# A change to a kernel

A Trainium2 kernel in Tile for eight cores. Each change is traced through the code before it is run; then its result is given, and at the end why.

## The inputs

From the reference program:

~~~python
kernel_name = 'mk_seq_preln_d1_jaxref_r8_87dfdf'
~~~

The reference program's inputs, by name, type and shape, before any split over the cores:

~~~text
L0_attn_x: bfloat16 [4, 1024, 128]
L0_attn_ln_gamma: bfloat16 [128]
L0_attn_ln_beta: bfloat16 [128]
L0_attn_w_qkv: bfloat16 [128, 3072]
L0_attn_w_out: bfloat16 [1024, 128]
L0_attn_b_out: bfloat16 [128]
L0_ffn_w_gate: bfloat16 [352, 128]
L0_ffn_w_up: bfloat16 [352, 128]
L0_ffn_w_down: bfloat16 [128, 352]
~~~

## The kernel

This version passes the check below.

~~~python
import numpy as np
import concourse.bass as bass
import concourse.tile as tile
from concourse import mybir
from concourse.masks import make_identity
F32 = mybir.dt.float32
BF = mybir.dt.bfloat16
I32 = mybir.dt.int32
F16 = mybir.dt.float16
R = mybir.dt.float32r
SHIFT = 4.0
RL_MIN = 1e-5
RL_MAX = 20.0
ALU = mybir.AluOpType
ACT = mybir.ActivationFunctionType
AX = mybir.AxisListType
EPS = 1e-5
MAGIC = 1.5 * 2.0**22
BIAS = 1.0 - 2.0**-22
def input_shard_spec():
    return {}
def _rope_table():
    inv_freq = 1.0 / 10000.0 ** (np.arange(0, 64, 2, dtype=np.float64) / 64)
    tab = np.zeros((2, 128, 2, 512), np.float32)
    for half in range(2):
        pos = np.zeros(512)
        for j in range(4):
            pos[j * 128 : (j + 1) * 128] = half * 512 + 4 * np.arange(128) + j
        for part in range(128):
            ang = pos * inv_freq[part % 32]
            tab[half, part, 0] = np.cos(ang)
            tab[half, part, 1] = np.sin(ang) * (-1.0 if (part // 32) % 2 == 0 else 1.0)
    return tab.astype(np.float16)
def _rsqrt(nc, pool, var, n, tag):
    y = pool.tile([128, n], F32, name=f"rs_y_{tag}")
    a = pool.tile([128, n], F32, name=f"rs_a_{tag}")
    h = pool.tile([128, n], F32, name=f"rs_h_{tag}")
    nc.vector.tensor_scalar(y[:].bitcast(I32), var.bitcast(I32), -0.5, 1597463007.0, ALU.mult, ALU.add)
    nc.vector.tensor_scalar(h[:], var, -0.5, None, ALU.mult)
    yield "op"
    for _ in range(2):
        if n == 1:
            nc.vector.scalar_tensor_tensor(a[:], y[:], h[:], y[:], ALU.mult, ALU.mult)
        else:
            nc.vector.tensor_tensor(a[:], y[:], y[:], ALU.mult)
            yield "op"
            nc.vector.tensor_tensor(a[:], a[:], h[:], ALU.mult)
        yield "op"
        nc.vector.scalar_tensor_tensor(y[:], a[:], 1.5, y[:], ALU.add, ALU.mult)
        yield "op"
    return y
def _quant(nc, pool, src, dst, n, tag, eng=None, half=False, rest=("op",)):
    eng = eng or nc.vector
    c = 0.5 if half else 1.0
    nb = n // 16
    v3 = lambda ap: ap.rearrange("p (b k) -> p b k", k=16)
    am = pool.tile([128, nb], F32, name=f"q_am_{tag}")
    s = pool.tile([128, nb], F32, name=f"q_s_{tag}")
    sb = pool.tile([128, nb], F32, name=f"q_sb_{tag}")
    inv = pool.tile([128, nb], F32, name=f"q_i_{tag}")
    v = pool.tile([128, n], F32, name=f"q_v_{tag}")
    m = pool.tile([128, n], F32, name=f"q_m_{tag}")
    nc.vector.tensor_reduce(am[:], v3(src), AX.X, ALU.max, apply_absolute_value=True)
    yield "op"
    nc.vector.tensor_scalar(sb[:], am[:], 1.0 / (6.0 * BIAS), 1e-12 / (c * BIAS), ALU.mult, ALU.max)
    nc.gpsimd.tensor_scalar(s[:], am[:], c / 6.0, 1e-12, ALU.mult, ALU.max)
    yield "op"
    nc.vector.reciprocal(inv[:], sb[:])
    yield "op"
    bc = lambda t: t[:].unsqueeze(2).to_broadcast([128, nb, 16])
    eng.tensor_tensor(v3(v[:]), v3(src), bc(inv), ALU.mult)
    yield from rest
    nc.vector.tensor_scalar(m[:].bitcast(I32), v[:].bitcast(I32), 0x7F800000, None, ALU.bitwise_and)
    yield "op"
    nc.vector.tensor_scalar(m[:], m[:], 1.0, MAGIC, ALU.max, ALU.mult)
    yield "op"
    eng.tensor_tensor(v[:], v[:], m[:], ALU.add)
    yield from rest
    eng.tensor_tensor(v[:], v[:], m[:], ALU.subtract)
    yield from rest
    eng.tensor_tensor(v3(dst), v3(v[:]), bc(s), ALU.mult)
    yield from rest
def kernel(tc, ins, outs):
    nc = tc.nc
    x = ins["L0_attn_x"]
    wqkv = ins["L0_attn_w_qkv"]
    wout = ins["L0_attn_w_out"]
    out = outs[0]
    tab_d = nc.inline_tensor(_rope_table(), name="rope_tab")
    from contextlib import ExitStack
    with ExitStack() as es:
        cst = es.enter_context(tc.sbuf_pool(name="cst", bufs=1))
        wk = es.enter_context(tc.sbuf_pool(name="wk", bufs=2))
        ptp = es.enter_context(tc.sbuf_pool(name="ptp", bufs=6))
        fk = es.enter_context(tc.sbuf_pool(name="fk", bufs=3))
        psS = es.enter_context(tc.psum_pool(name="psS", bufs=2))
        psO = es.enter_context(tc.psum_pool(name="psO", bufs=1))
        psM = es.enter_context(tc.psum_pool(name="psM", bufs=2))
        nc.scalar.preload_act_table(ACT.Exp)
        pid = nc.sync.partition_id()
        hh = nc.sync.snap(pid % 2)
        bat = nc.sync.snap(pid // 2)
        oh = 1 - hh
        xr = x[:, :, :].rearrange("b (h p j) d -> b h p (j d)", h=2, p=128, j=4)
        xin = [cst.tile([128, 512], BF, name=f"xin{b}") for b in range(2)]
        tab = [cst.tile([128, 2, 512], F16, name=f"tab{b}") for b in range(2)]
        wsb = cst.tile([128, 3, 512], BF, name="wsb")
        wo = cst.tile([128, 4, 128], BF, name="wo")
        gam = cst.tile([128, 1], BF, name="gam")
        bet = cst.tile([128, 1], BF, name="bet")
        bo = cst.tile([1, 128], BF, name="bo")
        fw = cst.tile([128, 1120], BF, name="fw")
        nc.sync.dma_start(
            out=xin[0][:], in_=xr[bass.ds(bat, 1), bass.ds(oh, 1)].rearrange("o q p f -> p (o q f)")
        )
        wv4 = wqkv[:, :].rearrange("k (t h c) -> k t h c", t=3, h=2)
        nc.sync.dma_start(
            out=wsb[:], in_=wv4[:, :, bass.ds(hh, 1), :].rearrange("k t o c -> k t (o c)")
        )
        nc.sync.dma_start(out=tab[0][:], in_=tab_d[bass.ds(oh, 1)].rearrange("o p t f -> p (o t) f"))
        nc.sync.dma_start(
            out=xin[1][:], in_=xr[bass.ds(bat, 1), bass.ds(hh, 1)].rearrange("o q p f -> p (o q f)")
        )
        nc.sync.dma_start(out=tab[1][:], in_=tab_d[bass.ds(hh, 1)].rearrange("o p t f -> p (o t) f"))
        nc.sync.dma_start(
            out=wo[:],
            in_=wout[:, :].rearrange("(h c p) n -> p h c n", h=2, p=128)[:, bass.ds(hh, 1)].rearrange(
                "p o c n -> p (o c) n"
            ),
        )
        nc.scalar.dma_start(out=gam[:], in_=ins["L0_attn_ln_gamma"][:].unsqueeze(1))
        nc.scalar.dma_start(out=bet[:], in_=ins["L0_attn_ln_beta"][:].unsqueeze(1))
        ident = cst.tile([128, 128], F32, name="ident")
        make_identity(nc, ident[:])
        shift = cst.tile([128, 1], F32, name="shift")
        nc.gpsimd.memset(shift[:], -SHIFT)
        vaug = cst.tile([128, 8, 8, 65], F16, name="vaug")
        nc.gpsimd.memset(vaug[:, :, :, 64:65], 1.0)
        nc.gpsimd.memset(fw[96:128, :], 0.0)
        ones1 = cst.tile([1, 128], BF, name="ones1")
        nc.gpsimd.memset(ones1[:], 1.0)
        nc.sync.dma_start(out=bo[:], in_=ins["L0_attn_b_out"][:].unsqueeze(0))
        for i, nm in enumerate(("L0_ffn_w_gate", "L0_ffn_w_up")):
            w = ins[nm]
            base = i * 384
            nc.sync.dma_start(
                out=fw[:, base : base + 256].rearrange("p (c k) -> p c k", c=2),
                in_=w[0:256, :].rearrange("(c p) k -> p c k", p=128),
            )
            nc.sync.dma_start(out=fw[0:96, base + 256 : base + 384], in_=w[256:352, :])
        nc.sync.dma_start(out=fw[:, 768:1120], in_=ins["L0_ffn_w_down"][:, :])
        wr = cst.tile([128, 5, 512], R, name="wr")
        wor = cst.tile([128, 4, 128], R, name="wor")
        gamf = cst.tile([128, 2], F32, name="gamf")
        xnT = [cst.tile([128, 512], R, name=f"xnT{b}") for b in range(2)]
        def run(g):
            while True:
                try:
                    next(g)
                except StopIteration as e:
                    return e.value
        def ln_block(b):
            st = wk.tile([128, 4, 6], F32, name="ln_st")
            mv = wk.tile([128, 4, 2], F32, name="ln_mv")
            vv = wk.tile([128, 4], F32, name="ln_vv")
            for j in range(4):
                nc.vector.bn_stats(st[:, j], xin[b][:, j * 128 : (j + 1) * 128])
                yield "op"
            for j in range(4):
                nc.vector.bn_aggr(mv[:, j], st[:, j])
                yield "op"
            nc.vector.tensor_scalar(vv[:], mv[:, :, 1], 1.0 + EPS, EPS * EPS, ALU.mult, ALU.add)
            yield "op"
            rs = yield from _rsqrt(nc, wk, vv[:], 4, "ln")
            xh = wk.tile([128, 512], F32, name="xh")
            for j in range(4):
                nc.vector.tensor_scalar(
                    xh[:, j * 128 : (j + 1) * 128],
                    xin[b][:, j * 128 : (j + 1) * 128],
                    mv[:, j, 0:1],
                    rs[:, j : j + 1],
                    ALU.subtract,
                    ALU.mult,
                )
                yield "op"
            tp = psM.tile([128, 512], F32, name="m")
            for j in range(4):
                nc.tensor.transpose(tp[:, j * 128 : (j + 1) * 128], xh[:, j * 128 : (j + 1) * 128], ident[:])
            nc.vector.tensor_scalar(xnT[b][:], tp[:], gamf[:, 0:1], gamf[:, 1:2], ALU.mult, ALU.add)
        qT = [[cst.tile([128, 512], F16, name=f"qT{p}{b}") for b in range(2)] for p in range(4)]
        kT = [[cst.tile([128, 512], F16, name=f"kT{p}{b}") for b in range(2)] for p in range(4)]
        def rope(t, p, b, eng):
            dst = (qT if t == 0 else kT)[p][b]
            pa = psM.tile([128, 512], F32, name="m")
            nc.tensor.matmul(pa[:], wr[:, t, p * 128 : (p + 1) * 128], xnT[b][:], start=True, stop=True)
            pb = psM.tile([128, 512], F32, name="m")
            nc.tensor.matmul(pb[:], wr[:, 3 + t, p * 128 : (p + 1) * 128], xnT[b][:], start=True, stop=True)
            m1 = wk.tile([128, 512], F16, name="rp1")
            m2 = wk.tile([128, 512], F16, name="rp2")
            nc.vector.tensor_tensor(m1[:], pa[:], tab[b][:, 0], ALU.mult)
            yield "step"
            nc.vector.tensor_tensor(m2[:], pb[:], tab[b][:, 1], ALU.mult)
            eng.tensor_tensor(dst[:], m1[:], m2[:], ALU.add)
            yield "step"
        def vproj(kt, on_act=False):
            b, j = divmod(kt, 4)
            pv = psM.tile([128, 512], F32, name="m")
            nc.tensor.matmul(pv[:], xnT[b][:, j * 128 : (j + 1) * 128], wr[:, 2], start=True, stop=True)
            src = pv[:].rearrange("p (h d) -> p h d", d=64)
            if on_act:
                nc.scalar.copy(vaug[:, kt, :, 0:64], src)
            else:
                nc.vector.tensor_copy(vaug[:, kt, :, 0:64], src)
        rl_all = cst.tile([128, 64], F32, name="rl_all")
        ve_all = cst.tile([128, 4], F32, name="ve_all")
        rl_n = [0]
        send0 = cst.tile([128, 512], F32, name="send0")
        every0 = cst.tile([128, 8, 512], F32, name="every0")
        part = cst.tile([128, 512], F32, name="part")
        res = [cst.tile([128, 128], BF, name=f"res{q}") for q in range(4)]
        every = [cst.tile([128, 8, 128], BF, name=f"every{q+1}") for q in range(4)]
        wqT = cst.tile([128, 2, 352], R, name="wqT")
        wdT = cst.tile([128, 3, 128], R, name="wdT")
        xb = cst.tile([128, 512], F32, name="xb")
        on0 = cst.tile([128, 4, 4, 128], F32, name="on0")
        oT0 = cst.tile([128, 4, 4, 128], R, name="oT0")
        fq = cst.tile([128, 1120], F32, name="fq")
        def wconv(t):
            wsv = wsb[:, t].rearrange("p (h two f) -> p h two f", two=2, f=32)
            wrv = wr[:, 3 + t].rearrange("p (h two f) -> p h two f", two=2, f=32)
            nc.gpsimd.tensor_copy(wrv[:, :, 0], wsv[:, :, 1])
            nc.gpsimd.tensor_copy(wrv[:, :, 1], wsv[:, :, 0])
        G, V = nc.gpsimd, nc.vector
        def wtrans(i):
            tp = psM.tile([128, 384], F32, name="m")
            for c in range(3):
                w = 128 if (c < 2 or i < 2) else 96
                nc.tensor.transpose(
                    tp[0:w, c * 128 : (c + 1) * 128],
                    fq[:, i * 384 + c * 128 : i * 384 + c * 128 + w],
                    ident[:],
                )
            if i < 2:
                nc.vector.tensor_copy(wqT[:, i], tp[:, 0:352])
            else:
                nc.vector.tensor_copy(wdT[:, 0:2].rearrange("p c f -> p (c f)"), tp[:, 0:256])
                nc.vector.tensor_copy(wdT[0:96, 2], tp[0:96, 256:384])
        def norm(o, dst):
            rl = rl_all[:, rl_n[0] : rl_n[0] + 4]
            rl_n[0] += 4
            nc.vector.reciprocal(rl, o[:, :, 64])
            nc.vector.tensor_tensor(dst, o[:, :, 0:64], rl.unsqueeze(2).to_broadcast([128, 4, 64]), ALU.mult)
        def otr0(p):
            tp = psM.tile([128, 512], F32, name="m")
            for qt in range(4):
                nc.tensor.transpose(tp[:, qt * 128 : (qt + 1) * 128], on0[:, p, qt], ident[:])
            nc.vector.tensor_copy(oT0[:, p].rearrange("p q f -> p (q f)"), tp[:])
        def oproj0():
            po = psM.tile([128, 512], F32, name="m")
            for qt in range(4):
                for p in range(4):
                    nc.tensor.matmul(
                        po[:, qt * 128 : (qt + 1) * 128], oT0[:, p, qt], wor[:, p], start=(p == 0), stop=(p == 3)
                    )
            nc.vector.tensor_copy(send0[:], po[:])
        def exchange0():
            inc = cc.remote_dma_broadcast_einops(
                every0[:], send0[:], remote_sem=cc.sems[0], repeat="R p f -> S p R f"
            )
            cc.wait_inc(cc.sems[0], inc, acquire=[every0[:]])
            nc.sync.dma_start(
                out=part[:],
                in_=every0[:]
                .rearrange("p (b h) f -> p b h f", h=2)[:, bass.ds(bat, 1), bass.ds(oh, 1), :]
                .rearrange("p o q f -> p (o q f)"),
            )
        def emit_S(st):
            s = psS.tile([128, 2, 512], F32, name="s")
            if st[0] == 0:
                _, p, kt = st
                for h in range(2):
                    hs = slice(h * 64, h * 64 + 64)
                    nc.tensor.matmul(
                        s[:, h],
                        kT[p][kt // 4][hs, (kt % 4) * 128 : (kt % 4 + 1) * 128],
                        qT[p][0][hs, :],
                        start=True,
                        stop=True,
                    )
            else:
                _, qt, p, k4 = st
                for kk in range(4):
                    for h in range(2):
                        hs = slice(h * 64, h * 64 + 64)
                        nc.tensor.matmul(
                            s[:, h, kk * 128 : (kk + 1) * 128],
                            kT[p][k4][hs, kk * 128 : (kk + 1) * 128],
                            qT[p][1][hs, qt * 128 : (qt + 1) * 128],
                            start=True,
                            stop=True,
                        )
            return s
        cur = {}
        def emit_PV(st, pt):
            if st[0] == 0:
                _, p, kt = st
                if kt == 0:
                    cur["oa"] = [psO.tile([128, 4, 65], F32, name=f"o{i}") for i in range(2)]
                oa = cur["oa"]
                for qt in range(4):
                    for h in range(2):
                        nc.tensor.matmul(
                            oa[qt // 2][:, (qt % 2) * 2 + h],
                            pt[:, h, qt * 128 : (qt + 1) * 128],
                            vaug[:, kt, 2 * p + h],
                            start=(kt == 0 and qt % 2 == 0 and h == 0),
                            stop=(kt == 7),
                            skip_group_check=True,
                        )
                if kt == 7:
                    for i in range(2):
                        norm(oa[i], on0[:, p, 2 * i : 2 * i + 2].rearrange("p q (h d) -> p (q h) d", d=64))
                    gens.append(block0_out(p))
            else:
                _, qt, p, k4 = st
                pp = p % 2
                if pp == 0 and k4 == 0:
                    cur["o"] = psO.tile([128, 4, 65], F32, name=f"o{p // 2}")
                if p == 0 and k4 == 0:
                    cur["on"] = wk.tile([128, 8, 64], F32, name="on")
                o, on = cur["o"], cur["on"]
                for kk in range(4):
                    for h in range(2):
                        nc.tensor.matmul(
                            o[:, pp * 2 + h],
                            pt[:, h, kk * 128 : (kk + 1) * 128],
                            vaug[:, k4 * 4 + kk, 2 * p + h],
                            start=(pp == 0 and k4 == 0 and kk == 0 and h == 0),
                            stop=(k4 == 1 and kk == 3),
                            skip_group_check=True,
                        )
                if pp == 1 and k4 == 1:
                    norm(o, on[:, (p // 2) * 4 : (p // 2) * 4 + 4])
                    if p == 3:
                        gens.append(ffn(qt, on))
        def block0_out(p):
            yield "step"
            otr0(p)
            yield "step"
            if p == 3:
                oproj0()
                yield "step"
                exchange0()
                nc.gpsimd.tensor_tensor(xb[:], xin[1][:], part[:], ALU.add)
        def ffn(qt, on):
            eng = V if qt == 3 else G
            yield "step"
            tp = psM.tile([128, 512], F32, name="m")
            for p in range(4):
                nc.tensor.transpose(
                    tp[:, p * 128 : (p + 1) * 128],
                    on[:, 2 * p : 2 * p + 2].rearrange("p h d -> p (h d)"),
                    ident[:],
                )
            oT = fk.tile([128, 512], R, name="oT")
            nc.vector.tensor_copy(oT[:], tp[:])
            yield "step"
            po = psM.tile([128, 128], F32, name="m")
            nc.tensor.matmul(po[:], ones1[:], bo[:], start=True, stop=False)
            for p in range(4):
                nc.tensor.matmul(po[:], oT[:, p * 128 : (p + 1) * 128], wor[:, p], start=False, stop=(p == 3))
            x2 = fk.tile([128, 128], F32, name="x2")
            nc.vector.tensor_tensor(x2[:], po[:], xb[:, qt * 128 : (qt + 1) * 128], ALU.add)
            yield "op"
            st = fk.tile([128, 6], F32, name="f_st")
            mv = fk.tile([128, 2], F32, name="f_mv")
            ve = ve_all[:, qt : qt + 1]
            nc.vector.bn_stats(st[:], x2[:])
            yield "op"
            nc.vector.bn_aggr(mv[:], st[:])
            yield "op"
            nc.vector.tensor_scalar(ve, mv[:, 1:2], EPS, None, ALU.add)
            yield "op"
            rs = yield from _rsqrt(nc, fk, ve, 1, "f")
            z = fk.tile([128, 128], F32, name="z")
            nc.vector.tensor_scalar(z[:], x2[:], mv[:, 0:1], rs[:], ALU.subtract, ALU.mult)
            yield "op"
            zq = fk.tile([128, 128], F32, name="zq")
            yield from _quant(nc, fk, z[:], zq[:], 128, "z")
            yield "step"
            tp = psM.tile([128, 128], F32, name="m")
            nc.tensor.transpose(tp[:], zq[:], ident[:])
            zT = fk.tile([128, 128], R, name="zT")
            nc.vector.tensor_copy(zT[:], tp[:])
            yield "step"
            g = psM.tile([128, 352], F32, name="m")
            nc.tensor.matmul(g[:], zT[:], wqT[:, 0], start=True, stop=True)
            y = psM.tile([128, 352], F32, name="m")
            nc.tensor.matmul(y[:], zT[:], wqT[:, 1], start=True, stop=True)
            if qt < 3:
                yield "step"
            th = fk.tile([128, 352], F32, name="th")
            nc.scalar.activation(th[:], g[:], ACT.Tanh, scale=0.5)
            yield "step"
            h1 = fk.tile([128, 352], F32, name="h1")
            nc.vector.scalar_tensor_tensor(h1[:], th[:], 1.0, g[:], ALU.add, ALU.mult)
            yield "op"
            nc.vector.tensor_tensor(h1[:], h1[:], y[:], ALU.mult)
            yield "op"
            hq = fk.tile([128, 352], F32, name="hq")
            yield from _quant(nc, fk, h1[:], hq[:], 352, "h", eng, half=True, rest=("op",) if qt == 3 else ("step", "step"))
            yield "step"
            tp = psM.tile([128, 384], F32, name="m")
            for c in range(3):
                w = 128 if c < 2 else 96
                nc.tensor.transpose(tp[0:w, c * 128 : (c + 1) * 128], hq[:, c * 128 : c * 128 + w], ident[:])
            hT = fk.tile([128, 3, 128], R, name="hT")
            nc.vector.tensor_copy(hT[:, 0:2].rearrange("p c f -> p (c f)"), tp[:, 0:256])
            nc.vector.tensor_copy(hT[0:96, 2], tp[0:96, 256:384])
            yield "step"
            pd = psM.tile([128, 128], F32, name="m")
            for c in range(3):
                w = 128 if c < 2 else 96
                nc.tensor.matmul(pd[:], hT[0:w, c], wdT[0:w, c], start=(c == 0), stop=(c == 2))
            nc.vector.tensor_tensor(res[qt][:], pd[:], x2[:], ALU.add)
            yield "step"
            inc = cc.remote_dma_broadcast_einops(
                every[qt][:], res[qt][:], remote_sem=cc.sems[1 + qt], repeat="R p f -> S p R f"
            )
            cc.wait_inc(cc.sems[1 + qt], inc, acquire=[every[qt][:]])
            ov = out[:, :, :].rearrange("b (h p j) d -> j p (b h) d", h=2, p=128, j=4)
            nc.sync.dma_start(out=ov[qt], in_=every[qt][:])
        def background():
            for v in (4, 6):
                vproj(v)
                vproj(v + 1)
                yield "step"
            for p in range(1, 4):
                yield from rope(1, p, 0, G)
                yield from rope(0, p, 0, G)
                yield from rope(1, p, 1, G)
                if p > 1:
                    yield from rope(0, p - 2, 1, G)
                if p == 2:
                    nc.gpsimd.tensor_copy(wor[:], wo[:])
            yield from rope(0, 2, 1, G)
            yield from rope(0, 3, 1, G)
        def wquant():
            for _ in range(8):
                yield "step"
            for _ in _quant(nc, cst, fw[:], fq[:], 1120, "w", G, rest=("step",) * 4):
                yield "step"
            for i in range(3):
                wtrans(i)
                yield "step"
        gens = []
        def advance(nops):
            live = list(gens)
            for _ in range(nops):
                for g in list(live):
                    try:
                        if next(g) == "step":
                            live.remove(g)
                    except StopIteration:
                        live.remove(g)
                        gens.remove(g)
        cc = es.enter_context(
            tc.collective(
                replica_groups=[list(range(8))], shared_outs=[every0[:]] + [e[:] for e in every], sems=5
            )
        )
        ET = mybir.EngineType
        es.enter_context(tc.manual_schedule(engines={ET.PE, ET.Activation, ET.DVE, ET.Pool}))
        wz = cst.tile([128, 512], BF, name="wz")
        nc.vector.memset(wz[:], 0.0)
        def warm(k, t):
            for i in range(k):
                nc.tensor.matmul(t, wz[:, 0:128], wz[:], start=True, stop=True)
        wt = psO.tile([128, 512], F32, name="o0")
        warm(14, wt[:])
        nc.scalar.copy(wr[:, 1], wsb[:, 1])
        nc.scalar.copy(wr[:, 0], wsb[:, 0])
        nc.scalar.copy(wr[:, 2], wsb[:, 2])
        wconv(1)
        wconv(0)
        nc.vector.tensor_copy(gamf[:, 0:1], gam[:])
        nc.vector.tensor_copy(gamf[:, 1:2], bet[:])
        l1 = ln_block(1)
        for k, _ in enumerate(ln_block(0)):
            if 8 <= k < 16 and k % 2:
                next(l1)
        warm(4, wt[:])
        rk, rq = rope(1, 0, 0, V), rope(0, 0, 0, V)
        next(rk)
        vs = [psS.tile([128, 2, 512], F32, name="s") for _ in range(2)]
        for kt in range(4):
            nc.tensor.matmul(
                vs[kt // 2][:, kt % 2], xnT[0][:, kt * 128 : (kt + 1) * 128], wr[:, 2], start=True, stop=True
            )
        for i in range(2):
            nc.scalar.copy(
                vaug[:, 2 * i : 2 * i + 2, :, 0:64], vs[i][:].rearrange("p k (h d) -> p k h d", d=64)
            )
        for _ in range(3):
            next(l1)
        next(rk)
        for _ in range(2):
            next(l1)
        next(rq)
        for _ in range(2):
            next(l1)
        next(rq)
        steps = [(0, p, kt) for p in range(4) for kt in range(8)]
        steps += [(1, qt, p, k4) for qt in range(4) for p in range(4) for k4 in range(2)]
        n = len(steps)
        S = {0: emit_S(steps[0]), 1: emit_S(steps[1])}
        run(l1)
        run(rope(1, 0, 1, V))
        gens.append(background())
        gens.append(wquant())
        P = {}
        for i in range(n):
            P[i] = ptp.tile([128, 2, 512], F16, name="pt")
            nc.scalar.activation(P[i][:], S.pop(i)[:], ACT.Exp, scale=0.125, bias=-SHIFT)
            if i:
                emit_PV(steps[i - 1], P.pop(i - 1))
            advance(5)
            if i + 2 < n:
                S[i + 2] = emit_S(steps[i + 2])
        emit_PV(steps[n - 1], P.pop(n - 1))
        while gens:
            advance(1000)
~~~

## The check

Each version is built for the chip and then run in the instruction-level simulator with its race detector on. The run must end, and the outputs must be finite and agree with the reference within bounds. A version can fail by a data race, a semaphore race, a deadlock, NaN or inf, wrong values, a read of memory that it has not written, or a refusal by the build. The simulator fills memory that was never written with NaN and refuses most reads of bytes that still belong to an earlier tile. Tile gives a tile its slot at its first write; tiles of one tag take their slots in the order in which the code first writes them, while other ready work may be reordered; a deadlock over slots is found when the kernel is built.

## Change 1, to the kernel above

~~~diff
--- before.py
+++ after.py
@@ -327,7 +327,7 @@
                 if pp == 0 and k4 == 0:
                     cur["o"] = psO.tile([128, 4, 65], F32, name=f"o{p // 2}")
                 if p == 0 and k4 == 0:
-                    cur["on"] = wk.tile([128, 8, 64], F32, name="on")
+                    cur["on"] = fk.tile([128, 8, 64], F32, name="on")
                 o, on = cur["o"], cur["on"]
                 for kk in range(4):
                     for h in range(2):
@@ -353,8 +353,9 @@
                 exchange0()
                 nc.gpsimd.tensor_tensor(xb[:], xin[1][:], part[:], ALU.add)
         def ffn(qt, on):
-            eng = V if qt == 3 else G
-            yield "step"
+            eng = G if qt < 2 else V
+            for _ in range(6 if qt == 0 else 2 if qt == 1 else 1):
+                yield "step"
             tp = psM.tile([128, 512], F32, name="m")
             for p in range(4):
                 nc.tensor.transpose(
@@ -397,7 +398,7 @@
             nc.tensor.matmul(g[:], zT[:], wqT[:, 0], start=True, stop=True)
             y = psM.tile([128, 352], F32, name="m")
             nc.tensor.matmul(y[:], zT[:], wqT[:, 1], start=True, stop=True)
-            if qt < 3:
+            if qt < 2:
                 yield "step"
             th = fk.tile([128, 352], F32, name="th")
             nc.scalar.activation(th[:], g[:], ACT.Tanh, scale=0.5)
@@ -408,7 +409,7 @@
             nc.vector.tensor_tensor(h1[:], h1[:], y[:], ALU.mult)
             yield "op"
             hq = fk.tile([128, 352], F32, name="hq")
-            yield from _quant(nc, fk, h1[:], hq[:], 352, "h", eng, half=True, rest=("op",) if qt == 3 else ("step", "step"))
+            yield from _quant(nc, fk, h1[:], hq[:], 352, "h", eng, half=True, rest=("op",) if qt >= 2 else ("step", "step"))
             yield "step"
             tp = psM.tile([128, 384], F32, name="m")
             for c in range(3):
@@ -431,6 +432,9 @@
             ov = out[:, :, :].rearrange("b (h p j) d -> j p (b h) d", h=2, p=128, j=4)
             nc.sync.dma_start(out=ov[qt], in_=every[qt][:])
         def background():
+            run(l1)
+            yield "step"
+            yield from rope(1, 0, 1, V)
             for v in (4, 6):
                 vproj(v)
                 vproj(v + 1)
@@ -489,8 +493,10 @@
         for k, _ in enumerate(ln_block(0)):
             if 8 <= k < 16 and k % 2:
                 next(l1)
-        warm(4, wt[:])
-        rk, rq = rope(1, 0, 0, V), rope(0, 0, 0, V)
+        warm(2, wt[:])
+        rk, rq = rope(1, 0, 0, G), rope(0, 0, 0, V)
+        for _ in range(8):
+            next(l1)
         next(rk)
         vs = [psS.tile([128, 2, 512], F32, name="s") for _ in range(2)]
         for kt in range(4):
@@ -501,21 +507,18 @@
             nc.scalar.copy(
                 vaug[:, 2 * i : 2 * i + 2, :, 0:64], vs[i][:].rearrange("p k (h d) -> p k h d", d=64)
             )
-        for _ in range(3):
+        next(l1)
+        next(rk)
+        next(l1)
+        next(rq)
+        next(l1)
+        next(rq)
+        for _ in range(5):
             next(l1)
-        next(rk)
-        for _ in range(2):
-            next(l1)
-        next(rq)
-        for _ in range(2):
-            next(l1)
-        next(rq)
         steps = [(0, p, kt) for p in range(4) for kt in range(8)]
         steps += [(1, qt, p, k4) for qt in range(4) for p in range(4) for k4 in range(2)]
         n = len(steps)
         S = {0: emit_S(steps[0]), 1: emit_S(steps[1])}
-        run(l1)
-        run(rope(1, 0, 1, V))
         gens.append(background())
         gens.append(wquant())
         P = {}
~~~

### Trace

1. The diff, in order.
- `cur["on"]` moves from pool `wk` (2 slots) to `fk` (3 slots); [128, 8, 64] F32, 2048 bytes per partition.
- `ffn`: the engine is `G` for qt 0 and 1 and `V` for 2 and 3. The opening "step" yields become 6, 2, 1, 1.
- `ffn`: the yield between the `g`/`y` matmuls and the Tanh exists only for qt < 2. It touches how long two `psM` tag "m" slots are held.
- `_quant` for h: `rest=("op",)` for qt >= 2.
- `background()` gains `run(l1)`, a step, and `rope(1, 0, 1, V)` at its head.
- Prologue: `warm` 4 becomes 2; `rk` adds on `G`; eight `next(l1)` come before `next(rk)`.
- Prologue: the other `next(l1)` calls are redistributed. `run(l1)` and `run(rope(1, 0, 1, V))` before the loop are removed.

2. `on` in `fk`. The first write of the tile for qt=0 is the `norm` after p=1, k4=1, and its last reader is the transpose in `ffn(0)`. `ffn(0)` is appended at the PV of step 39, so at i=40. Six steps take i=40..45, and the transposes come at i=46. The tile for qt=1 is first written at the PV of step 43 (i=44), and that of qt=2 at i=52. Would two tiles live at once overflow? Three slots hold them, and the fourth tile (first written at i=60) comes after i=46. Growth is 3·2048 − 2·2048 = 2048 bytes per partition, which is small. Closed.

3. Inputs of `ffn(0)`. `block0_out(3)` is appended at i=32 (PV of step 31): a yield at 32, `otr0` at 33, `oproj0` at 34, `exchange0` and the `xb` write at 35. The `xb` read at i≥46 is later in the code. Closed. The `V`/`G` choice only touches `v`, `src`, `inv`, `m`, `s` and `dst`, which are SBUF tiles; the h1 source is SBUF as well, so `G` sees no PSUM operand.

4. The `psM` tag "m" slots in `ffn`. `g` and `y` occupy both slots until the two h1 lines. For qt = 2 the yield before Tanh is gone, so they are held for a shorter time. For qt 0 and 1 the hold is the same as before, but the start shifts. Could another generator take an "m" tile in that gap? After its six yields `ffn(0)` transposes at i=46; `ffn(1)` is appended at i=48, yields at 48 and 49, and transposes at i=50. These two now run closer together.
The calls of `ffn(0)`, with five ops per advance: i=46 transposes and `oT`, step. i=47: `po`, `x2`, then op yields; x2, bn_stats, bn_aggr, ve and the first rsqrt yield use the five. i=48: the four rsqrt yields, then z. i=49: the zq quant yields, nine of them, so 49 and 50 with the step at the tenth, on the fifth call of 50. i=51: zT. i=52: `g`, `y`, step. i=53: Tanh, step. i=54: the h1 lines release them.
`ffn(1)`, four advances behind: transposes at 50, `po` at 51, `z` at 52, quant at 53 and 54, its next "m" tile at 55. No "m" tile is taken by `ffn(1)` in 52..54. Closed for this pair.

5. The count of `l1`. `ln_block` yields 4 + 4 + 1, then `_rsqrt` with n=4 yields 1 + 2·3 = 7, then 4: 20 in all. The `ln_block(0)` loop does next at k=9, 11, 13, 15: 4. Then 8, giving 12; then three singles, giving 15; then 5, giving 20. A bare `next(l1)` raises only on call 21, so no StopIteration escapes. The remainder, transposes and `xnT[1]`, is left to `run(l1)`. Closed.

6. `rk` on `G`. `eng.tensor_tensor(dst[:], m1[:], m2[:], ALU.add)` takes F16 SBUF tiles only, so the Trainium skill's ban on PSUM for GpSimd is respected; the PSUM reads of `pa` and `pb` stay on `nc.vector`. `rp1` and `rp2` have two slots for two ropes. Closed.

7. The moved work in `background()`. Each call of `advance(5)` removes a generator from `live` at its first "step", and `background` yields nothing but "step", so it moves one segment per trip. A `rope` has two: `pa`, `pb`, `m1`; then `m2` and the write of `dst`. By trip:
- i=0: `run(l1)`, `xnT[1]` written.
- i=1, 2: `rope(1, 0, 1)`; `kT[0][1]` written at 2.
- i=3: `vproj(4)`, `vproj(5)`. i=4: `vproj(6)`, `vproj(7)`.
- i=5, 6: `rope(1, 1, 0)`; `kT[1][0]` written at 6.
- i=7, 8: `rope(0, 1, 0)`; `qT[1][0]` written at 8.
- i=9, 10: `rope(1, 1, 1)`; `kT[1][1]` written at 10.

8. Readers of those tiles. At the end of trip i the loop runs `S[i + 2] = emit_S(steps[i + 2])`. Step 4 = (0, 0, 4) is emitted at i=2, after the advance that writes `kT[0][1]`: in time, with no slack. `xnT[1]` is written at i=0 and first read at i=1. `vaug` 4 is written at i=3, and the PV of step 4 is at i=5; `vaug` 6 at i=4, PV at i=7. All three close.

9. Is `qT[1][0]` ready for p=1? `steps[8]` is (0, 1, 0), emitted at the end of i=6. It runs `nc.tensor.matmul(s[:, h], kT[p][kt // 4][hs, ...], qT[p][0][hs, :], ...)` with p=1, kt=0. `kT[1][0]` was written in the same trip. `qT[1][0]` is written by `rope(0, 1, 0, G)` at i=8, two trips later.
Step 9 = (0, 1, 1), emitted at the end of i=7, reads it too. Step 10 at i=8 is the first in order.

10. Does anything else write `qT[1][0]` earlier? The prologue ropes `rk` and `rq` write `kT[0][0]` and `qT[0][0]`. No memset covers `qT`. It is a `cst` tile of its own name with one slot, so nothing supplies its bytes. Before the change `background` started with `vproj`, so `rope(0, 1, 0)` finished at i=5, one trip ahead of i=6; the three new segments move it to 8.
Could the scheduler put the write first? Dependencies are tracked in code order, and a read coded ahead of the write makes the write wait on the read. PE and Pool are also under `manual_schedule`. No reordering can supply the data.

11. Later deadlines. p=2: `qT[2][0]` is written at i=14 and step 16 is emitted at i=14, in time. p=3: written at i=22, step 24 emitted at i=22. `kT[1][1]` at 10 serves step 12 at 10. `qT[0][1]` at 18 serves step 32 at i=30. Only p=1 misses.

12. Weighing. The only certain fault is the score matmul of step 8 reading `qT[1][0]` two trips before any instruction writes it; it lies early and on every schedule. The simulator meets unwritten bytes there, before NaN could reach an output. A build-time complaint about the unplaced tile is less likely. The forecast is a read of memory never written.

Verdict before the run: it reads memory that it has not written, or goes out of bounds (chance of passing: 3 in 100).

### Result

The version deadlocked.

~~~text
concourse.bass_interp.DeadlockException: Deadlock detected!
Tile m_1628 (needed by I-1629, InstMatmult from kernel.py::361) is waiting for a slot of tag 'm' (without tag= or offset=, a tile's tag is its name) of pool 'psM' (bufs=2); all of that tag's slots are held by m_1600, m_1602.
If the tiles on a line above must be live at the same time, raise bufs= for their tag or give some of them another tag.
Core 0, ins I-1630, InstMatmult from kernel.py::361 deadlocked waiting for instruction I-1629, InstMatmult from kernel.py::361 to start in instruction I-1630
Core 0, ins I-1631, InstMatmult from kernel.py::361 deadlocked waiting for instruction I-1629, InstMatmult from kernel.py::361 to start in instruction I-1631
Core 0, ins I-1634, InstTensorCopy from kernel.py::367 deadlocked waiting for instruction I-1632, InstMatmult from kernel.py::361 to complete in instruction I-1634
Core 0, ins I-1634, InstTensorCopy from kernel.py::367 deadlocked waiting for instruction I-1629, InstMatmult from kernel.py::361 to complete in instruction I-1634
Core 0, ins I-1634, InstTensorCopy from kernel.py::367 deadlocked waiting for instruction I-1630, InstMatmult 
~~~

## Trying a fix

The message has `m_1628`, first written by I-1629 at line 361, find both `psM` slots held by `m_1600` and `m_1602`, likely `g` and `y` of `ffn(1)`. I-1634 at 367 fits the `oT` copy. Two opening yields put `g`/`y` at i=56, Tanh at 57, h1 at 58. `ffn(2)` transposes at 57, its copy ahead of h1 on DVE. A repair can code h1 first: without its yield before Tanh, h1 leads trip 57. The same slip recurs: `ffn(2)` holds `g`/`y` from i=63 into the first drain, where `ffn(0)`, ahead of it, transposes `hq`; a seventh opening yield moves that past h1. Step 9's late `qT[1][0]` needs two background segments fewer, which merging the vproj segments into the next rope supplies.

~~~diff
--- before.py
+++ after.py
@@ -355,5 +355,5 @@
         def ffn(qt, on):
             eng = G if qt < 2 else V
-            for _ in range(6 if qt == 0 else 2 if qt == 1 else 1):
+            for _ in range(7 if qt == 0 else 2 if qt == 1 else 1):
                 yield "step"
             tp = psM.tile([128, 512], F32, name="m")
@@ -399,5 +399,5 @@
             y = psM.tile([128, 352], F32, name="m")
             nc.tensor.matmul(y[:], zT[:], wqT[:, 1], start=True, stop=True)
-            if qt < 2:
+            if qt < 1:
                 yield "step"
             th = fk.tile([128, 352], F32, name="th")
@@ -439,5 +439,4 @@
                 vproj(v)
                 vproj(v + 1)
-                yield "step"
             for p in range(1, 4):
                 yield from rope(1, p, 0, G)
~~~

`ffn(0)` holds `g`/`y` from i=53 to 55; `ffn(1)` takes an "m" tile at 50, 51 and, after h1, 55. `ffn(1)` releases `g` in trip 57 before `ffn(2)` transposes. In the drain, `ffn(0)` uses "m" in trips 2 and 3, after the h1 of `ffn(2)`. `qT[1][0]` is written at i=6, just ahead of its read. Several margins are zero, and `x2` of `ffn(3)` reuses a slot just after `ffn(0)` reads it, yet every count closes. Chance of passing: 87 in 100.

The patched version passed the check.

The pass confirms that the three edits together keep the build from deadlocking and the outputs right; the patched version was not run on a chip. It does not show the first-drain hold or the late `qT[1][0]` as faults of their own, since no run tested a hunk alone. The patch cures the cycle by order. It gives up the yield before Tanh in `ffn(1)`, a trip of `ffn(0)`'s start, and the spread of the `vproj` calls.

## Why change 1 failed

A "m" tile coded while one generator holds both slots across a yield needs the release coded ahead of the tile's own copy, where the two are on one engine under `manual_schedule`. By the check, tiles of one tag are first written in code order, so a later `tp` cannot go before `g` and `y`; DVE is under `manual_schedule`, so the h1 line is not moved ahead of the `oT` copy. Before the change every `ffn` had one opening yield and started eight trips after the last, which coded the first h1 line just ahead of the next transposes.

For `qT[1][0]` the rule is that a read coded ahead of the first write finds nothing written. Before the change `rope(0, 1, 0, G)` finished at i=5, one trip ahead.

On a chip. The build stops while the instructions are being ordered, so no program exists and nothing reaches a chip.

The trace in hindsight. Step 4 stopped short, though its counts hold. It tested `ffn(0)` against `ffn(1)`, found them four advances apart, and wrote "Closed for this pair". It never ran `ffn(1)` against `ffn(2)`, whose delay is one yield, nor the drain, where `ffn(0)` is served ahead of `ffn(2)`.

Steps 9 to 11 hold on recount. No run shows the fault they found, because the build stopped first; in the patched version `qT[1][0]` is written at i=6, in the trip whose end emits step 8. Step 12 erred in calling it the only certain fault and in ranking it as met first. The build-time stop it weighed was a complaint about the unplaced tile, not one over the `psM` slots.

To carry over. When a change shifts the starting delays of generators that share a tag, tabulate those that are live together, the drain included, and look for a tile coded while all slots of the tag are held and no release is coded ahead of it.
